# A change to a kernel

A Trainium2 kernel in raw Bass. Each change is traced through the code before it is run; then its result is given, and at the end why.

## The kernel

This version passes the check below. Parts that the changes do not touch are left out, as marked.

~~~python
from contextlib import ExitStack
import concourse.bass as bass
from concourse import mybir
ALU = mybir.AluOpType
ACT = mybir.ActivationFunctionType
AX = mybir.AxisListType
F32 = mybir.dt.float32
F32R = mybir.dt.float32r
F16 = mybir.dt.float16
BF16 = mybir.dt.bfloat16
P = 128
EPS = 1e-5
HEADS = 16
LAG = 3
DMA = 16
def at_least(eng, sem, value):
    if isinstance(value, int) and value <= 0:
        return
    eng.wait_ge(sem, value)
def xattn_ffn(nc, x, ctx, norm_g, norm_b, tnorm_g, tnorm_b, Wq, bq, Wk, bk, Wv, bv,
              U1, V1, b1, U2, V2, b2, out):
    B, T, D = x.shape
    N, L = ctx.shape[1], ctx.shape[2]
    HD = D // HEADS
    RANK, F = V1.shape
    assert D == 512 and RANK == P and HD == 32
    DC, LC, FC = D // P, L // P, F // P
    TB = 512
    TT = TB // P
    BLOCKS = B * T // TB
    PER_B = T // TB
    G = HEADS // 4
    J = 4
    KS = 3 * HD + 2
    VW = HD + 1
    HALF = HEADS // 2
    SCALE = float(HD) ** -0.5
    xf = x.rearrange("b t d -> (b t) d")
    of = out.rearrange("b t d -> (b t) d")
    with ExitStack() as stack:
        def sb(name, shape, dt=F32):
            return stack.enter_context(nc.sbuf_tensor(name, shape, dt))
        def psum(name):
            return stack.enter_context(nc.psum_tensor(name, [P, 512], F32))
        def sem(name):
            return stack.enter_context(nc.semaphore(name))
        wq = sb("wq", [P, 2, DC, D], F32R)
        u1 = sb("u1", [P, 2, DC, RANK], F32R)
        v1 = sb("v1", [P, 2, F], F32R)
        u2 = sb("u2", [P, 2, FC, RANK], F32R)
        v2 = sb("v2", [P, 2, D], F32R)
        bqs = sb("bqs", [P, DC])
        b1s = sb("b1s", [P, FC])
        q_bias = sb("q_bias", [P, DC])
# ... lines 55 to 69 stand in the diff
        kbd = sb("kbd", [P, G, J * N], F32R)
        vs = sb("vs", [N, HEADS, 3, VW], BF16)
        st1 = sb("st1", [P, TT, 6])
        mv1 = sb("mv1", [P, TT, 2])
        ln1 = sb("ln1", [P, 6, TT])
        st2 = ytmp[:, 0, 0:TT * 6].rearrange("p (t s) -> p t s", t=TT)
        mv2 = sb("mv2", [P, TT, 2])
        ln2 = sb("ln2", [P, 4, TT])
        rinv = sb("rinv", [P, 2, 2, HALF])
        mneg = ytmp[:, 1, 0:TT * HEADS].rearrange("p (t h) -> p t h", t=TT)
        msp = ytmp[:, 1, TT * HEADS:3 * TT * HEADS].rearrange("p (t h) -> p t h", t=TT)
        mrow = ytmp[0:2 * HEADS, 0, :]
        pair = [psum(f"pair{i}") for i in range(2)]
        sc = [psum(f"sc{i}") for i in range(2)]
        dv = [psum(f"dv{i}") for i in range(4)]
        k_dram = nc.dram_tensor("k_dram", (2, P, G, B, N), F32, kind="Internal").ap()
        v_dram = nc.dram_tensor("v_dram", (B, N, HEADS * 3 * VW), BF16, kind="Internal").ap()
# ... lines 87 to 96 left out
        u1_raw = stage(DC, RANK, P)
        u2_raw = stage(FC, RANK, P)
        v1_raw = x1[:, :, :].rearrange("p t d -> p (t d)")
        qflat = ql[:, :, :].rearrange("p g t -> p (g t)")
# ... lines 101 to 111 stand in the diff
        ks_in = sem("ks_in"); kbd_in = sem("kbd_in"); vs_in = sem("vs_in")
        q_in = sem("q_in"); m_in = sem("m_in")
        consts = sem("consts"); cleared = sem("cleared"); const_step = sem("const_step")
        setup_pe = sem("setup_pe"); setup_dve = sem("setup_dve"); setup_step = sem("setup_step")
# ... lines 116 to 133 stand in the diff
        Q_DMAS, K_DMAS, KBD_DMAS = 3 * J, 3 * J, J
        class Turn:
            def __init__(self, k, has_next=True, has_x=True):
                self.k, self.has_next, self.has_x = k, has_next, has_x
                if has_next:
                    p0 = PROLOGUE_PAIR + 14 * k
                    self.q, self.t2, self.pu1, self.pu2, self.t1 = p0, p0 + 4, p0 + 8, p0 + 9, p0 + 10
# ... lines 141 to 149 stand in the diff
        last = Turn(BLOCKS - 1, has_next=False, has_x=False)
        def run(eng, body):
            body(first)
# ... lines 153 to 156 left out
        T1_FIRST, Q_FIRST, T1_SECOND = 0, 4, 8
        block = stack.enter_context(nc.Block())
        @block.sync
        def _(sp):
            def tokens(ap, j):
                return ap[bass.ds(j * TB, TB), :].rearrange("(t p) d -> p t d", p=P)
# ... lines 163 to 173 left out
            def stack_q():
                for row, part in ((0, qh), (HD, ql), (2 * HD, qh)):
                    for j in range(J):
                        sp.dma_start(qs[row:row + HD, j].bitcast(F32),
                                     part[HD * j:HD * (j + 1)].bitcast(F32)).then_inc(q_in, DMA)
            def stack_max():
                for part in range(2):
# ... lines 181 to 187 stand in the diff
                sp.dma_start(dst, src).then_inc(vec_in, DMA)
            sp.dma_start(wq_raw, Wq.rearrange("(c p) n -> p c n", p=P)).then_inc(wq_in, DMA)
# ... lines 190 to 196 stand in the diff
            sp.dma_start(v1_raw, V1).then_inc(v1_in, DMA)
            for g in range(G):
# ... lines 199 to 205 stand in the diff
            sp.wait_ge(k_saved, DMA * 2 * G)
# ... lines 207 to 246 stand in the diff
            def three(o, w, m, first_pass, last_pass, names=None):
                pe.matmul(o, w(0), m(0), start=first_pass, stop=False)
                pe.matmul(o, w(0), m(1), start=False, stop=False)
                return pe.matmul(o, w(1), m(0), start=False, stop=last_pass)
            def pair_bank(use, u):
                at_least(pe, pair_lo, use - 1)
                return pair[u % 2]
            def dv_bank(use, u):
# ... lines 255 to 261 stand in the diff
                    bank = pair_bank(use + c, c)
# ... lines 263 to 277 stand in the diff
                pe.matmul(bank[:, 0:J * N], qh[:, g, P * tt:P * (tt + 1)], kbd[:, g, :],
                          start=True, stop=True).then_inc(dv_full, 1)
            def turn_max(use, blk):
                pe.wait_ge(m_lo, blk + 1)
                at_least(pe, dv_free, use - 3)
# ... lines 283 to 297 stand in the diff
                for b in range(B):
                    mm = pe.transpose(dv[c][:, N * b:N * (b + 1)], c_nrm[:, b, P * c:P * (c + 1)], ident[0:N, 0:N])
                mm.then_inc(setup_pe, 1)
            pe.wait_ge(wq_in, DMA)
            pe.wait_ge(vec_in, DMA * 7)
            for g in range(G):
                for c in range(DC):
                    mm = pe.matmul(dv[3][:, g:g + 1], wq_raw[:, c, P * g:P * (g + 1)], nb[:, c:c + 1],
                                   start=(c == 0), stop=(c == DC - 1))
            mm.then_inc(setup_pe, 1)
            pe.wait_ge(wkv_in, DMA * 2)
            pe.wait_ge(setup_dve, LC)
            for g in range(G):
                for c in range(LC):
                    mm = pe.matmul((pair + sc)[g][:, 0:B * N], wk_raw[:, c, P * g:P * (g + 1)], c_t[:, c, :],
                                   start=(c == 0), stop=(c == LC - 1))
                mm.then_inc(setup_pe, 1)
            for n, b in enumerate(reversed(range(B))):
                for c in range(LC):
                    mm = pe.matmul(dv[n][0:N, :], c_t[:, c, N * b:N * (b + 1)], wv_raw[:, c, :],
                                   start=(c == 0), stop=(c == LC - 1))
                mm.then_inc(setup_pe, 1)
# ... lines 320 to 329 stand in the diff
            for s in range(TT * G):
                max_pass(0, s)
            pe.wait_ge(norm1, TT * 2)
            turn_x(T1_SECOND)
# ... lines 334 to 347 stand in the diff
                        bank = dv_bank(t.pv + u, u)
                        if t is not first and u == 0:
                            pe.wait_ge(vs_in, DMA * k)
                        for hh in range(HALF):
                            h = HALF * half + hh
                            if tt == 0:
                                pe.wait_ge(pl_odd if h % 2 else pl_even, HALF * k + h // 2 + 1)
                            o = bank[:, VW * hh:VW * (hh + 1)]
                            w = [pw[0:N, i, TB * h + P * tt:TB * h + P * (tt + 1)] for i in range(2)]
                            terms = [(0, 0), (0, 1), (0, 2), (1, 0), (1, 1)]
# ... lines 358 to 371 stand in the diff
                    pe.wait_ge(pair_hi, t.q + G)
                    pe.wait_ge(kbd_in, DMA * KBD_DMAS * (k + 2))
                for s in range(FC + LAG):
                    if s < FC:
                        bank = sc_bank(t.v1 + s, s)
                        three(bank[:], lambda i: v1[:, i, P * s:P * (s + 1)], lambda i: mid[:, i, :],
                              True, True).then_inc(sc_full, 1)
                        if t.has_next:
                            max_pass(t.sa, s)
                    if s >= LAG:
                        f = s - LAG
# ... lines 383 to 404 stand in the diff
                act.wait_ge(pair_full, use + 1)
                if bias is None:
                    act.activation(o, pair[u % 2][:], ACT.Copy).then_inc(pair_hi, 1)
                else:
                    act.activation(o, pair[u % 2][:], ACT.Identity, bias=bias).then_inc(pair_hi, 1)
# ... lines 410 to 417 left out
            act.wait_ge(setup_dve, LC + 1)
            for g in range(G):
                high(Q_FIRST + g, g, qh[:, g, :], q_bias[:, g:g + 1])
            for c in range(DC):
# ... lines 422 to 456 stand in the diff
                        high(t.t1 + c, c, xt[:, 0, c, :])
            run(act, body)
        @block.vector
        def _(dve):
            def low(use, u, o, hi, bias=None):
                dve.wait_ge(pair_hi, use + 1)
                if bias is None:
                    dve.tensor_tensor(o, pair[u % 2][:], hi.bitcast(F32), ALU.subtract).then_inc(pair_lo, 1)
                else:
                    dve.scalar_tensor_tensor(out=o, in0=pair[u % 2][:], scalar=bias, in1=hi.bitcast(F32),
                                             op0=ALU.add, op1=ALU.subtract).then_inc(pair_lo, 1)
            def stats(src, st, mv, part, done, n):
                for tt in range(TT):
                    ins = dve.bn_stats(st[:, tt, :], src[:, tt, :])
                ins.then_inc(part, 1)
                dve.wait_ge(part, n + 1)
                dve.nop().then_inc(dve_waited, 1)
                for tt in range(TT):
                    ins = dve.bn_aggr(mv[:, tt, :], st[:, tt, :])
                ins.then_inc(done, 1)
# ... lines 477 to 482 left out
            def split_max(blk, use):
                dve.wait_ge(dv_free, use)
                hi, lo = msp[:, :, 0:HEADS], msp[:, :, HEADS:2 * HEADS]
                dve.tensor_copy(hi.bitcast(F32R), mneg).then_inc(m_hi, 1)
                dve.wait_ge(m_hi, blk + 1)
                dve.tensor_tensor(lo.bitcast(F32R), mneg, hi, ALU.subtract).then_inc(m_lo, 1)
# ... lines 489 to 499 stand in the diff
            ins.then_inc(ctx_stats, 1)
            dve.wait_ge(ctx_stats, 1)
            for b in range(B):
                ins = dve.bn_aggr(mv2[0:N, b, :], st2[0:N, b, :])
            ins.then_inc(ctx_stats, 1)
            dve.wait_ge(ctx_coef, 2)
            for b in range(B):
                ins = dve.tensor_scalar(c_nrm[:, b, :], c_raw[:, b, :], mv2[0:N, b, 0:1], ln2[0:N, 1, b:b + 1],
# ... lines 508 to 517 left out
            for c in range(DC):
                ins = dve.tensor_scalar(wq[:, 0, c, :], wq_raw[:, c, :], ng[:, c:c + 1], None, ALU.mult)
            ins.then_inc(wq_hi, 1)
            dve.wait_ge(wq_hi, 1)
            for c in range(DC):
                ins = dve.scalar_tensor_tensor(out=wq[:, 1, c, :], in0=wq_raw[:, c, :], scalar=ng[:, c:c + 1],
                                               in1=wq[:, 0, c, :].bitcast(F32), op0=ALU.mult, op1=ALU.subtract)
# ... lines 525 to 540 stand in the diff
                vf = ytmp[0:N, 1, :].rearrange("n (h d) -> n h d", h=HEADS)
                if n:
                    dve.wait_ge(v_saved, DMA * n)
                dve.wait_ge(setup_pe, LC + 1 + G + n + 1)
                dve.tensor_tensor(ytmp[0:N, 1, :], dv[n][0:N, :], bv_all, ALU.add).then_inc(m_red, 1)
                step += 1
                dve.wait_ge(m_red, step)
                for i in range(3):
                    part = vs[:, :, i, 0:HD]
                    dve.tensor_copy(part, vf).then_inc(m_red, 1)
                    step += 1
                    dve.wait_ge(m_red, step)
                    if i < 2:
                        dve.tensor_tensor(vf, vf, part, ALU.subtract).then_inc(m_red, 1)
                        step += 1
                        dve.wait_ge(m_red, step)
                dve.nop().then_inc(setup_dve, 1)
            for c in range(DC):
# ... lines 559 to 567 stand in the diff
            for c in range(DC):
# ... lines 569 to 591 stand in the diff
                        u = 2 * tt + half
                        bank = dv[u % 4][:, 0:HALF * VW].rearrange("p (h w) -> p h w", w=VW)
                        dve.wait_ge(dv_full, t.pv + u + 1)
                        dve.reciprocal(rinv[:, tt % 2, half, :], bank[:, :, HD]).then_inc(rinv_done, 1)
                        dve.wait_ge(rinv_done, 2 * TT * k + u + 1)
                        dve.tensor_tensor(
                            ytmp[:, tt % 2, 256 * half:256 * (half + 1)].rearrange("p (h d) -> p h d", d=HD),
                            bank[:, :, 0:HD],
                            rinv[:, tt % 2, half, :].unsqueeze(2).to_broadcast([P, HALF, HD]),
# ... lines 601 to 622 stand in the diff
                if t.has_next:
                    save_max(k + 1, t.mt)
# ... lines 625 to 635 stand in the diff
                mean, var = mv1[:, :, 0], mv1[:, :, 1]
                s = LN1_STEPS * n
                pool.nop().then_inc(pool_waited, 1)
                pool.tensor_scalar(ln1[:, 0, :], var, EPS, 1.0, ALU.add, ALU.mult).then_inc(ln1_step, 1)
                pool.wait_ge(ln1_step, s + 1)
                pool.tensor_tensor(ln1[:, 1, :], ln1[:, 0, :], mhalf[:], ALU.pow).then_inc(ln1_step, 1)
                pool.wait_ge(ln1_step, s + 2)
                pool.tensor_tensor(ln1[:, 2, :], var, ln1[:, 1, :], ALU.mult).then_inc(ln1_step, 1)
                pool.wait_ge(ln1_step, s + 3)
                pool.tensor_tensor(ln1[:, 3, :], ln1[:, 2, :], ln1[:, 1, :], ALU.mult).then_inc(ln1_step, 1)
                pool.wait_ge(ln1_step, s + 4)
                pool.nop().then_inc(pool_waited, 1)
                pool.tensor_scalar(ln1[:, 0, :], ln1[:, 3, :], EPS, 1.0, ALU.add, ALU.mult).then_inc(ln1_step, 1)
                pool.wait_ge(ln1_step, s + 5)
                pool.tensor_tensor(ln1[:, 2, :], ln1[:, 0, :], mhalf[:], ALU.pow).then_inc(ln1_step, 1)
                pool.wait_ge(ln1_step, s + 6)
                pool.tensor_tensor(ln1[:, 4, :], ln1[:, 1, :], ln1[:, 2, :], ALU.mult).then_inc(ln1_step, 1)
                pool.wait_ge(ln1_step, s + 7)
                pool.tensor_tensor(ln1[:, 3, :], mean, ln1[:, 4, :], ALU.mult).then_inc(ln1_step, 1)
                pool.wait_ge(ln1_step, s + 8)
                pool.nop().then_inc(pool_waited, 1)
                pool.tensor_scalar(ln1[:, 5, :], ln1[:, 3, :], -1.0, 0.0, ALU.mult, ALU.add).then_inc(ln1_step, 1)
# ... lines 658 to 664 stand in the diff
            pool.wait_ge(const_step, 1)
            pool.affine_select(out=ident[:], in_=ident[:], compare_op=ALU.not_equal, fill=1.0, base=0,
# ... lines 667 to 681 left out
            for n, (w, w_raw) in enumerate(((u1, u1_raw), (v2, v2_raw[:, 0, :]), (u2, u2_raw), (v1, v1_raw))):
                pool.wait_ge(w_hi, n + 1)
                pool.tensor_tensor(w[:, 1], w_raw, w[:, 0].bitcast(F32), ALU.subtract).then_inc(w_lo, 1)
                if n == 1:
                    pool.wait_ge(st1_done, 2)
                    coefficients1(1)
                    pool.wait_ge(pair_full, T1_FIRST + DC)
                    for tt in range(TT):
                        normalise(tt)
# ... lines 691 to 705 stand in the diff
                pool.wait_ge(ln2_step, s + 2)
                pool.tensor_tensor(ln2[:, 2, :], mv2[:, :, 0], ln2[:, 1, :], ALU.mult).then_inc(ln2_step, 1)
# ... lines 708 to 728 stand in the diff
        'L0_ffn_U1', 'L0_ffn_V1', 'L0_ffn_b1', 'L0_ffn_U2', 'L0_ffn_V2', 'L0_ffn_b2']
_CHUNKED = {'L0_xattn_norm_g', 'L0_xattn_norm_b', 'L0_xattn_tnorm_g', 'L0_xattn_tnorm_b', 'L0_xattn_bq',
# ... lines 731 to 750 left out
~~~

## The check

Each version is built for the chip and then run in the instruction-level simulator with its race detector on. The run must end, and the outputs must be finite and agree with the reference within bounds. A version can fail by a data race, a semaphore race, a deadlock, NaN or inf, wrong values, a read of memory that it has not written, or a refusal by the build. The simulator fills memory that was never written with NaN and refuses most reads of bytes that still belong to an earlier tile. The race detector takes semaphore waits and drains, with what follows from them, as order. Queue order serves between TensorE's matmuls and transposes, except in the row-tile case below; on another engine it does not order a compute instruction's write after an earlier compute instruction's read, whatever the distance. It also counts as data races, when nothing orders them, two engines on one PSUM bank and 32-partition quadrant, reads included; two matmuls from different row tiles of one tiling mode into one bank and quadrant; and two Pool instructions in which different Q7 cores both read or both write the same 16 partitions, the cores being counted from each operand's start partition. A wait on an engine's compute instruction covers its earlier compute instructions. Most reads of SBUF or PSUM bytes last written under another tensor's name are refused, padding included.

## Change 1, to the kernel above

~~~diff
--- before.py
+++ after.py
@@ -55,15 +55,15 @@
         b2_all = sb("b2_all", [P, D])
         ident = sb("ident", [P, P])
         mhalf = sb("mhalf", [P, TT])
-        xa = sb("xa", [P, TT, D])
         x1 = sb("x1", [P, TT, D])
         xn = sb("xn", [P, TT, D])
         ytmp = sb("ytmp", [P, 2, D])
         xt = sb("xt", [P, 2, DC, TB], F32R)
+        x1t = sb("x1t", [P, 2, DC, TB], F32R)
         qh = sb("qh", [P, G, TB], F32R)
         ql = sb("ql", [P, G, TB])
-        qs = sb("qs", [KS, J, G, TB], F32R)
-        pt = sb("pt", [P, 4, TB])
+        qs = sb("qs", [P, J, G, TB], F32R)
+        pt = xn[0:N]
         pw = sb("pw", [P, 2, HEADS * TB], F16)
         mid = sb("mid", [P, 2, TB], F32R)
         ks = sb("ks", [KS, J, G, N], F32R)
@@ -101,11 +101,12 @@
         c_raw = qflat[0:N, 0:B * L].rearrange("p (b l) -> p b l", b=B)
         c_nrm = qflat[0:N, B * L:2 * B * L].rearrange("p (b l) -> p b l", b=B)
         c_t = qflat[:, 2 * B * L:2 * B * L + LC * B * N].rearrange("p (c n) -> p c n", c=LC)
-        kf = pt[:, 0, 0:B * N]
-        k_hl = pt[:, 1, 0:2 * B * N].rearrange("p (i n) -> p i n", i=2)
-        bv_all = pt[0:N, 2, :]
-        ng, nb, tg, tb, bks = (pt[:, 3, 4 * i:4 * i + n] for i, n in enumerate((DC, DC, LC, LC, DC)))
-        xa_in = sem("xa_in"); x1_in = sem("x1_in"); out_done = sem("out_done")
+        vecs = 2 * B * L + LC * B * N
+        ng, nb, tg, tb, bks = (qflat[:, vecs + 4 * i:vecs + 4 * i + n] for i, n in enumerate((DC, DC, LC, LC, DC)))
+        kf = ytmp[:, 0, 0:B * N]
+        k_hl = [qs[:, g, 0:2, 0:B * N] for g in range(G)]
+        bv_all = b2_all[0:N, :]
+        x_in = sem("x_in"); x1_in = sem("x1_in"); out_done = sem("out_done")
         ctx_in = sem("ctx_in"); vec_in = sem("vec_in"); row_in = sem("row_in")
         wq_in = sem("wq_in"); wkv_in = sem("wkv_in"); v1_in = sem("v1_in"); ffn_in = sem("ffn_in")
         k_saved = sem("k_saved"); v_saved = sem("v_saved")
@@ -116,18 +117,18 @@
         ctx_stats = sem("ctx_stats"); ctx_coef = sem("ctx_coef")
         w_hi = sem("w_hi"); w_lo = sem("w_lo"); wq_hi = sem("wq_hi"); wq_lo = sem("wq_lo")
         pair_full = sem("pair_full"); pair_hi = sem("pair_hi"); pair_lo = sem("pair_lo")
-        sc_full = sem("sc_full"); sc_free = sem("sc_free")
+        sc_full = sem("sc_full"); sc_done = sem("sc_done")
         dv_full = sem("dv_full"); dv_free = sem("dv_free")
-        exp_done = sem("exp_done"); ph_done = sem("ph_done")
+        ph_odd = sem("ph_odd")
         pl_even = sem("pl_even"); pl_odd = sem("pl_odd")
         st1_part = sem("st1_part"); st1_done = sem("st1_done"); ln1_step = sem("ln1_step")
         norm1 = sem("norm1")
         rinv_done = sem("rinv_done"); x1_sum = sem("x1_sum")
         st2_part = sem("st2_part"); st2_done = sem("st2_done"); ln2_step = sem("ln2_step")
         norm2 = sem("norm2"); x1_b2 = sem("x1_b2")
-        gelu_done = sem("gelu_done"); h_hi = sem("h_hi"); h_even = sem("h_even"); h_odd = sem("h_odd")
+        h_hi = sem("h_hi"); h_even = sem("h_even"); h_odd = sem("h_odd")
         u2_done = sem("u2_done")
-        m_red = sem("m_red"); m_hi = sem("m_hi"); m_lo = sem("m_lo"); m_row = sem("m_row")
+        m_red = sem("m_red"); m_hi = sem("m_hi"); m_lo = sem("m_lo")
         dve_waited = sem("dve_waited"); pool_waited = sem("pool_waited")
         LN1_STEPS, LN2_STEPS = 9, 4
         PROLOGUE_PAIR, PROLOGUE_DV = 3 * 4, TT * G + TT
@@ -141,9 +142,10 @@
                 else:
                     p0 = PROLOGUE_PAIR + 14 * k - 4
                     self.q, self.t2, self.pu1, self.pu2, self.t1 = None, p0, p0 + 4, p0 + 5, None
-                d0 = PROLOGUE_DV + 32 * k
-                self.pv, self.sa, self.mt = d0, d0 + 8, d0 + 24
-                self.v2 = d0 + 28 if has_next else d0 + 8
+                self.pu2_before = PROLOGUE_PAIR + 14 * (k - 1) + 9
+                d0 = PROLOGUE_DV - TT + 32 * k
+                self.v2, self.pv, self.sa, self.mt = d0, d0 + 4, d0 + 12, d0 + 28
+                self.v2_last = d0 + 12
                 self.sb, self.v1 = 32 * k, 32 * k + 16
         first = Turn(0)
         last_x = Turn(BLOCKS - 2, has_x=False)
@@ -181,7 +183,7 @@
                     sp.dma_start(qs[3 * HD + part:3 * HD + part + 1].bitcast(F32)
                                  .rearrange("p j g t -> p (j g) t"),
                                  mrow[HEADS * part:HEADS * (part + 1), :]).then_inc(m_in, DMA)
-            sp.dma_start(xa[:], tokens(xf, 0)).then_inc(xa_in, DMA)
+            sp.dma_start(xn[:], tokens(xf, 0)).then_inc(x_in, DMA)
             sp.dma_start(c_raw, ctx.rearrange("b n l -> n b l")).then_inc(ctx_in, DMA)
             for dst, src in ((ng, norm_g), (nb, norm_b), (tg, tnorm_g), (tb, tnorm_b), (bqs[:], bq),
                              (bks, bk), (b1s[:], b1)):
@@ -190,7 +192,6 @@
             sp.dma_start(wk_raw, Wk.rearrange("(c p) n -> p c n", p=P)).then_inc(wkv_in, DMA)
             sp.dma_start(wv_raw, Wv.rearrange("(c p) n -> p c n", p=P)).then_inc(wkv_in, DMA)
             sp.dma_start(bv_all, bv.rearrange("(a d) -> a d", a=1).to_broadcast([N, D])).then_inc(row_in, DMA)
-            sp.dma_start(b2_all[:], b2.rearrange("(a d) -> a d", a=1).to_broadcast([P, D])).then_inc(row_in, DMA)
             sp.dma_start(u1_raw, U1.rearrange("(c p) n -> p c n", p=P)).then_inc(ffn_in, DMA)
             sp.dma_start(v2_raw[:, 0, :], V2).then_inc(ffn_in, DMA)
             sp.dma_start(u2_raw, U2.rearrange("(c p) n -> p c n", p=P)).then_inc(ffn_in, DMA)
@@ -199,7 +200,9 @@
                 sp.wait_ge(setup_dve, LC + 1 + g + 1)
                 for part in range(2):
                     sp.dma_start(k_dram[part, :, g].rearrange("p b n -> p (b n)"),
-                                 k_hl[:, part, :]).then_inc(k_saved, DMA)
+                                 k_hl[g][:, part, :].bitcast(F32)).then_inc(k_saved, DMA)
+            sp.wait_ge(pair_full, T1_FIRST + DC)
+            sp.dma_start(xn[:], tokens(xf, 1)).then_inc(x_in, DMA)
             for n, b in enumerate(reversed(range(B))):
                 sp.wait_ge(setup_dve, LC + 1 + G + n + 1)
                 sp.dma_start(v_dram[b], vs[:].rearrange("n h i w -> n (h i w)")).then_inc(v_saved, DMA)
@@ -207,40 +210,44 @@
             sp.wait_ge(cleared, 2)
             load_diagonal(0)
             load_keys(0)
-            sp.wait_ge(norm1, TT)
-            sp.dma_start(xa[:], tokens(xf, 1)).then_inc(xa_in, DMA)
+            sp.dma_start(b2_all[:], b2.rearrange("(a d) -> a d", a=1).to_broadcast([P, D])).then_inc(row_in, DMA)
             sp.wait_ge(pair_lo, Q_FIRST + G)
             stack_q()
-            sp.wait_ge(m_row, 1)
+            sp.wait_ge(dv_free, PROLOGUE_DV)
             stack_max()
             def body(t):
                 k = t.k
-                if t is first:
-                    sp.wait_ge(w_lo, 4)
-                at_least(sp, out_done, DMA * k)
-                sp.dma_start(x1[:], tokens(xf, k)).then_inc(x1_in, DMA)
                 if t is not first:
-                    sp.wait_ge(dv_full, t.pv)
+                    sp.wait_ge(dv_full, t.v2)
                     sp.dma_start(vs[:].rearrange("n h i w -> n (h i w)"),
                                  v_dram[bass.ds(k // PER_B, 1)].rearrange("b n f -> (b n) f")
                                  ).then_inc(vs_in, DMA)
                 else:
                     sp.wait_ge(v_saved, DMA * B)
-                if t.has_x:
-                    sp.wait_ge(norm1, TT * (k + 2))
-                    sp.dma_start(xa[:], tokens(xf, k + 2)).then_inc(xa_in, DMA)
-                if t.has_next:
-                    sp.wait_ge(dv_full, t.pv)
+                if t.has_next:
+                    sp.wait_ge(dv_full, t.v2)
                     load_diagonal((k + 1) // PER_B)
+                if t is first:
+                    sp.wait_ge(w_lo, 4)
+                else:
+                    sp.wait_ge(dv_free, t.v2 + TT)
+                    sp.dma_start(tokens(of, k - 1), x1[:]).then_inc(out_done, DMA)
+                    sp.wait_ge(out_done, DMA * k)
+                sp.dma_start(x1[:], tokens(xf, k)).then_inc(x1_in, DMA)
+                if t.has_next:
                     sp.wait_ge(sc_full, t.sb + HEADS)
                     load_keys((k + 1) // PER_B)
                     sp.wait_ge(pair_lo, t.q + G)
                     stack_q()
-                    sp.wait_ge(m_row, k + 2)
+                if t.has_x:
+                    sp.wait_ge(pair_full, t.t2 + DC)
+                    sp.dma_start(xn[:], tokens(xf, k + 2)).then_inc(x_in, DMA)
+                if t.has_next:
+                    sp.wait_ge(dv_free, t.mt + TT)
                     stack_max()
-                sp.wait_ge(dv_free, t.v2 + TT)
-                sp.dma_start(tokens(of, k), x1[:]).then_inc(out_done, DMA)
             run(sp, body)
+            sp.wait_ge(dv_free, last.v2_last + TT)
+            sp.dma_start(tokens(of, BLOCKS - 1), x1[:]).then_inc(out_done, DMA)
             sp.wait_ge(out_done, DMA * BLOCKS)
         @block.tensor
         def _(pe):
@@ -255,7 +262,7 @@
                 at_least(pe, dv_free, use - 3)
                 return dv[u % 4]
             def sc_bank(use, u):
-                at_least(pe, sc_free, use - 1)
+                at_least(pe, sc_done, use - 1)
                 return sc[u % 2]
             def turn_x(use):
                 for c in range(DC):
@@ -263,15 +270,15 @@
                     for tt in range(TT):
                         mm = pe.transpose(bank[:, P * tt:P * (tt + 1)], xn[:, tt, P * c:P * (c + 1)], ident[:])
                     mm.then_inc(pair_full, 1)
-            def project_q(use, g, between=None):
-                bank = pair_bank(use + g, g)
-                for c in range(DC):
-                    mm = three(bank[:], lambda i: wq[:, i, c, P * g:P * (g + 1)],
-                               lambda i: xt[:, i, c, :], c == 0, c == DC - 1)
-                    if c == DC - 1:
-                        mm.then_inc(pair_full, 1)
-                    if between:
-                        between(c)
+            def project_q(use, g, c, x_use):
+                if c == 0:
+                    pair_bank(use + g, g)
+                if g == 0:
+                    pe.wait_ge(pair_lo, x_use + c + 1)
+                mm = three(pair[g % 2][:], lambda i: wq[:, i, c, P * g:P * (g + 1)],
+                           lambda i: xt[:, i, c, :], c == 0, c == DC - 1)
+                if c == DC - 1:
+                    mm.then_inc(pair_full, 1)
             def max_pass(use, s):
                 tt, g = divmod(s, G)
                 bank = dv_bank(use + s, s)
@@ -283,15 +290,19 @@
                 for tt in range(TT):
                     mm = pe.transpose(dv[0][0:2 * HEADS, P * tt:P * (tt + 1)], msp[:, tt, :], ident[:])
                 mm.then_inc(dv_full, TT)
-            def scores(t, g, j):
-                h = J * g + j
+            def scores(t, h):
+                g, j = divmod(h, J)
                 bank = sc_bank(t.sb + h, h)
                 if h == 0:
                     pe.wait_ge(q_in, DMA * Q_DMAS * (t.k + 1))
                     pe.wait_ge(m_in, DMA * 2 * (t.k + 1))
                     pe.wait_ge(ks_in, DMA * K_DMAS * (t.k + 1))
-                pe.matmul(bank[0:N, :], ks[:, j, g, :], qs[:, j, g, :],
+                pe.matmul(bank[0:N, :], ks[:, j, g, :], qs[0:KS, j, g, :],
                           start=True, stop=True).then_inc(sc_full, 1)
+            def output_rows(use, tt):
+                bank = dv_bank(use + tt, tt)
+                three(bank[:], lambda i: mid[:, i, P * tt:P * (tt + 1)], lambda i: v2[:, i, :],
+                      True, True).then_inc(dv_full, 1)
             pe.wait_ge(consts, 1)
             pe.wait_ge(setup_step, 1)
             for c in range(LC):
@@ -320,10 +331,10 @@
             pe.wait_ge(norm1, TT)
             pe.wait_ge(setup_dve, LC + 1 + 2)
             turn_x(T1_FIRST)
-            pe.wait_ge(pair_lo, T1_FIRST + DC)
             pe.wait_ge(wq_lo, 1)
             for g in range(G):
-                project_q(Q_FIRST, g)
+                for c in range(DC):
+                    project_q(Q_FIRST, g, c, T1_FIRST)
             pe.wait_ge(pair_hi, Q_FIRST + G)
             pe.wait_ge(kbd_in, DMA * KBD_DMAS)
             pe.wait_ge(setup_dve, LC + 1 + G + B)
@@ -334,14 +345,17 @@
             turn_max(TT * G, 0)
             def body(t):
                 k = t.k
-                if t.has_next:
-                    pe.wait_ge(pair_lo, t.q)
-                    for g in range(G):
-                        project_q(t.q, g, lambda j: scores(t, g, j))
-                else:
-                    for g in range(G):
-                        for j in range(J):
-                            scores(t, g, j)
+                if t is not first:
+                    pe.wait_ge(pair_lo, t.pu2_before + 1)
+                    output_rows(t.v2, 0)
+                    output_rows(t.v2, 1)
+                for h in range(HEADS):
+                    scores(t, h)
+                    if h < 2:
+                        if t is not first:
+                            output_rows(t.v2, 2 + h)
+                    elif h < 2 + (G - 1) * DC and t.has_next:
+                        project_q(t.q, (h - 2) // DC, (h - 2) % DC, t.q - DC)
                 for tt in range(TT):
                     for half in range(2):
                         u = 2 * tt + half
@@ -358,14 +372,17 @@
                             for n, (i, v) in enumerate(terms):
                                 mm = pe.matmul(o, w[i], vs[:, h, v, :], start=(n == 0), stop=(n == len(terms) - 1))
                         mm.then_inc(dv_full, 1)
+                if t.has_next:
+                    for c in range(DC):
+                        project_q(t.q, G - 1, c, t.q - DC)
                 pe.wait_ge(norm2, TT * (k + 1))
                 turn_x(t.t2)
-                pe.wait_ge(pair_lo, t.t2 + DC)
                 if t is first:
                     pe.wait_ge(w_lo, 4)
                 bank = pair_bank(t.pu1, 0)
                 for c in range(DC):
-                    mm = three(bank[:], lambda i: u1[:, i, c, :], lambda i: xt[:, i, c, :], c == 0, c == DC - 1)
+                    pe.wait_ge(pair_lo, t.t2 + c + 1)
+                    mm = three(bank[:], lambda i: u1[:, i, c, :], lambda i: x1t[:, i, c, :], c == 0, c == DC - 1)
                 mm.then_inc(pair_full, 1)
                 pe.wait_ge(pair_lo, t.pu1 + 1)
                 if t.has_next:
@@ -383,22 +400,18 @@
                         if f == 0:
                             acc = pair_bank(t.pu2, 1)
                         pe.wait_ge(h_odd if f % 2 else h_even, FC // 2 * k + f // 2 + 1)
-                        mm = three(acc[:], lambda i: u2[:, i, f, :], lambda i: xt[:, i, f % 4, :],
+                        mm = three(acc[:], lambda i: u2[:, i, f, :], lambda i: x1t[:, i, f % 4, :],
                                    f == 0, f == FC - 1)
-                        mm.then_inc(u2_done, 1)
-                pe.wait_ge(u2_done, FC * (k + 1))
-                pe.nop().then_inc(pair_full, 1)
+                        mm.then_inc(u2_done if f < FC - 1 else pair_full, 1)
                 if t.has_next:
                     turn_max(t.mt, k + 1)
                 if t.has_x:
                     pe.wait_ge(norm1, TT * (k + 3))
                     turn_x(t.t1)
-                pe.wait_ge(pair_lo, t.pu2 + 1)
-                for tt in range(TT):
-                    bank = dv_bank(t.v2 + tt, tt)
-                    three(bank[:], lambda i: mid[:, i, P * tt:P * (tt + 1)], lambda i: v2[:, i, :],
-                          True, True).then_inc(dv_full, 1)
             run(pe, body)
+            pe.wait_ge(pair_lo, last.pu2 + 1)
+            for tt in range(TT):
+                output_rows(last.v2_last, tt)
         @block.scalar
         def _(act):
             def high(use, u, o, bias=None):
@@ -422,35 +435,39 @@
                 high(T1_SECOND + c, c, xt[:, 0, c, :])
             def body(t):
                 k = t.k
-                for g in range(G):
-                    for j in range(J):
-                        h = J * g + j
-                        act.wait_ge(sc_full, t.sb + h + 1)
-                        at_least(act, pl_odd if h % 2 else pl_even, HALF * k + (h - 4) // 2 + 1)
-                        act.activation(pt[0:N, h % 4, :], sc[h % 2][0:N, :], ACT.Exp).then_inc(exp_done, 1)
-                        act.wait_ge(exp_done, HEADS * k + h + 1)
-                        act.nop().then_inc(sc_free, 1)
-                    if t.has_next:
+                for h in range(HEADS):
+                    act.wait_ge(sc_full, t.sb + h + 1)
+                    at_least(act, pl_odd if h % 2 else pl_even, HALF * k + (h - 4) // 2 + 1)
+                    ins = act.activation(pt[:, h % 4, :], sc[h % 2][0:N, :], ACT.Exp)
+                    if h % 2 == 0:
+                        ins = act.activation(pw[0:N, 0, TB * h:TB * (h + 1)], sc[0][0:N, :], ACT.Exp)
+                    ins.then_inc(sc_done, 1)
+                    if t.has_next and h > 2 and (h - 2) % DC == DC - 1:
+                        g = (h - 2) // DC
                         if g == 0:
                             act.wait_ge(q_in, DMA * Q_DMAS * (k + 1))
                         high(t.q + g, g, qh[:, g, :], q_bias[:, g:g + 1])
+                if t.has_next:
+                    high(t.q + G - 1, G - 1, qh[:, G - 1, :], q_bias[:, G - 1:G])
                 act.wait_ge(ln2_step, LN2_STEPS * (k + 1))
                 for tt in range(TT):
                     act.activation(xn[:, tt, :], x1[:, tt, :], ACT.Identity, bias=ln2[:, 3, tt:tt + 1],
                                    scale=ln2[:, 1, tt:tt + 1]).then_inc(norm2, 1)
                 for c in range(DC):
-                    high(t.t2 + c, c, xt[:, 0, c, :])
+                    high(t.t2 + c, c, x1t[:, 0, c, :])
                 high(t.pu1, 0, mid[:, 0, :])
                 if t.has_next:
                     act.wait_ge(q_in, DMA * Q_DMAS * (k + 2))
                 for f in range(FC):
                     act.wait_ge(sc_full, t.v1 + f + 1)
                     if f >= 4:
-                        act.wait_ge(h_odd if f % 2 else h_even, FC // 2 * k + (f - 4) // 2 + 1)
-                    act.activation(ql[:, f % 4, :], sc[f % 2][:], ACT.Gelu_apprx_tanh,
-                                   bias=b1s[:, f:f + 1]).then_inc(gelu_done, 1)
-                    act.wait_ge(gelu_done, FC * k + f + 1)
-                    act.nop().then_inc(sc_free, 1)
+                        act.wait_ge(u2_done, (FC - 1) * k + f - 3)
+                    ins = act.activation(ql[:, f % 4, :], sc[f % 2][:], ACT.Gelu_apprx_tanh,
+                                         bias=b1s[:, f:f + 1])
+                    if f % 2 == 0:
+                        ins = act.activation(x1t[:, 0, f % 4, :], sc[0][:], ACT.Gelu_apprx_tanh,
+                                             bias=b1s[:, f:f + 1])
+                    ins.then_inc(sc_done, 1)
                 high(t.pu2, 1, mid[:, 0, :])
                 if t.has_x:
                     for c in range(DC):
@@ -489,11 +506,9 @@
             def save_max(blk, use):
                 at_least(dve, m_in, DMA * 2 * blk)
                 dve.wait_ge(dv_full, use + TT)
-                dve.tensor_copy(mrow, dv[0][0:2 * HEADS, :]).then_inc(m_row, 1)
-                dve.wait_ge(m_row, blk + 1)
-                dve.nop().then_inc(dv_free, TT)
-            dve.wait_ge(xa_in, DMA)
-            stats(xa, st1, mv1, st1_part, st1_done, 0)
+                dve.tensor_copy(mrow, dv[0][0:2 * HEADS, :]).then_inc(dv_free, TT)
+            dve.wait_ge(x_in, DMA)
+            stats(xn, st1, mv1, st1_part, st1_done, 0)
             dve.wait_ge(ctx_in, DMA)
             for b in range(B):
                 ins = dve.bn_stats(st2[0:N, b, :], c_raw[:, b, :])
@@ -525,16 +540,14 @@
             ins.then_inc(wq_lo, 1)
             for g in range(G):
                 dve.wait_ge(setup_pe, LC + 1 + g + 1)
-                if g:
-                    dve.wait_ge(k_saved, DMA * 2 * g)
+                dve.wait_ge(setup_dve, LC + 1 + g)
                 dve.tensor_scalar(kf, (pair + sc)[g][:, 0:B * N], bks[:, g:g + 1], SCALE,
                                   ALU.add, ALU.mult).then_inc(m_red, 1)
                 dve.wait_ge(m_red, 2 * g + 1)
-                dve.tensor_copy(k_hl[:, 0, :].bitcast(F32R), kf).then_inc(m_red, 1)
+                dve.tensor_copy(k_hl[g][:, 0, :], kf).then_inc(m_red, 1)
                 dve.wait_ge(m_red, 2 * g + 2)
-                dve.tensor_tensor(k_hl[:, 1, :].bitcast(F32R), kf, k_hl[:, 0, :],
-                                  ALU.subtract).then_inc(setup_dve, 1)
-            dve.wait_ge(row_in, DMA * 2)
+                dve.tensor_tensor(k_hl[g][:, 1, :], kf, k_hl[g][:, 0, :].bitcast(F32), ALU.subtract).then_inc(setup_dve, 1)
+            dve.wait_ge(row_in, DMA)
             dve.wait_ge(cleared, 3)
             step = 2 * G
             for n, b in enumerate(reversed(range(B))):
@@ -559,9 +572,9 @@
                 low(T1_FIRST + c, c, xt[:, 1, c, :], xt[:, 0, c, :])
             for g in range(G):
                 low(Q_FIRST + g, g, ql[:, g, :].bitcast(F32R), qh[:, g, :], q_bias[:, g:g + 1])
-            dve.wait_ge(xa_in, DMA * 2)
+            dve.wait_ge(x_in, DMA * 2)
             dve.wait_ge(norm1, TT)
-            stats(xa, st1, mv1, st1_part, st1_done, 1)
+            stats(xn, st1, mv1, st1_part, st1_done, 1)
             for s in range(TT * G):
                 reduce_max(0, s)
             split_max(0, TT * G)
@@ -569,23 +582,28 @@
                 low(T1_SECOND + c, c, xt[:, 1, c, :], xt[:, 0, c, :])
             save_max(0, TT * G)
             dve.wait_ge(w_lo, 4)
+            def output_rows(blk, use, tt):
+                if tt == 0:
+                    dve.wait_ge(x1_b2, TT * (blk + 1))
+                dve.wait_ge(dv_full, use + tt + 1)
+                dve.tensor_tensor(x1[:, tt, :], dv[tt][:], x1[:, tt, :], ALU.add).then_inc(dv_free, 1)
             def body(t):
                 k = t.k
-                for g in range(G):
-                    for j in range(J):
-                        h = J * g + j
-                        dve.wait_ge(exp_done, HEADS * k + h + 1)
+                if t is not first:
+                    output_rows(k - 1, t.v2, 0)
+                    output_rows(k - 1, t.v2, 1)
+                for h in range(HEADS):
+                    if h < 2 and t is not first:
+                        output_rows(k - 1, t.v2, 2 + h)
+                    if h % 2:
+                        dve.wait_ge(sc_done, t.sb + h + 1)
                         hi, lo = (pw[0:N, i, TB * h:TB * (h + 1)] for i in range(2))
-                        dve.tensor_copy(hi, pt[0:N, h % 4, :]).then_inc(ph_done, 1)
-                        if h % 2:
-                            dve.wait_ge(ph_done, HEADS * k + h + 1)
-                            dve.tensor_tensor(lo, pt[0:N, h % 4, :], hi, ALU.subtract).then_inc(pl_odd, 1)
-                    if t.has_next:
+                        dve.tensor_copy(hi, pt[:, h % 4, :]).then_inc(ph_odd, 1)
+                        dve.wait_ge(ph_odd, HALF * k + h // 2 + 1)
+                        dve.tensor_tensor(lo, pt[:, h % 4, :], hi, ALU.subtract).then_inc(pl_odd, 1)
+                    if t.has_next and h > 2 and (h - 2) % DC == DC - 1:
+                        g = (h - 2) // DC
                         low(t.q + g, g, ql[:, g, :].bitcast(F32R), qh[:, g, :], q_bias[:, g:g + 1])
-                    if t.has_x and g == G - 2:
-                        dve.wait_ge(xa_in, DMA * (k + 3))
-                        dve.wait_ge(norm1, TT * (k + 2))
-                        stats(xa, st1, mv1, st1_part, st1_done, k + 2)
                 dve.wait_ge(x1_in, DMA * (k + 1))
                 for tt in range(TT):
                     for half in range(2):
@@ -601,22 +619,44 @@
                             ALU.mult).then_inc(dv_free, 1)
                     dve.wait_ge(dv_free, t.pv + 2 * tt + 2)
                     dve.tensor_tensor(x1[:, tt, :], x1[:, tt, :], ytmp[:, tt % 2, :], ALU.add).then_inc(x1_sum, 1)
-                dve.wait_ge(x1_sum, TT * (k + 1))
-                stats(x1, st2, mv2, st2_part, st2_done, k)
+                    dve.wait_ge(x1_sum, TT * k + tt + 1)
+                    ins = dve.bn_stats(st2[:, tt, :], x1[:, tt, :])
+                ins.then_inc(st2_part, 1)
+                dve.wait_ge(st2_part, k + 1)
+                dve.nop().then_inc(dve_waited, 1)
+                for tt in range(TT):
+                    ins = dve.bn_aggr(mv2[:, tt, :], st2[:, tt, :])
+                ins.then_inc(st2_done, 1)
+                if t.has_next:
+                    low(t.q + G - 1, G - 1, ql[:, G - 1, :].bitcast(F32R), qh[:, G - 1, :], q_bias[:, G - 1:G])
                 for c in range(DC):
-                    low(t.t2 + c, c, xt[:, 1, c, :], xt[:, 0, c, :])
+                    low(t.t2 + c, c, x1t[:, 1, c, :], x1t[:, 0, c, :])
                 low(t.pu1, 0, mid[:, 1, :], mid[:, 0, :])
                 for f in range(FC):
-                    dve.wait_ge(gelu_done, FC * k + f + 1)
-                    if f >= 4:
-                        dve.wait_ge(u2_done, FC * k + f - 3)
-                    dve.tensor_copy(xt[:, 0, f % 4, :], ql[:, f % 4, :]).then_inc(h_hi, 1)
+                    if f % 2:
+                        dve.wait_ge(sc_done, t.v1 + f + 1)
+                        if f >= 4:
+                            dve.wait_ge(u2_done, (FC - 1) * k + f - 3)
+                        dve.tensor_copy(x1t[:, 0, f % 4, :], ql[:, f % 4, :]).then_inc(h_hi, 1)
                     if t.has_next:
                         reduce_max(t.sa, f)
-                    if f % 2 == 0:
-                        dve.wait_ge(h_hi, FC * k + f + 1)
-                        dve.tensor_tensor(xt[:, 1, f % 4, :], ql[:, f % 4, :], xt[:, 0, f % 4, :].bitcast(F32),
-                                          ALU.subtract).then_inc(h_even, 1)
+                    if f % 2:
+                        dve.wait_ge(h_hi, FC // 2 * k + f // 2 + 1)
+                        dve.tensor_tensor(x1t[:, 1, f % 4, :], ql[:, f % 4, :], x1t[:, 0, f % 4, :].bitcast(F32),
+                                          ALU.subtract).then_inc(h_odd, 1)
+                    if t.has_x:
+                        if f == 4:
+                            dve.wait_ge(x_in, DMA * (k + 3))
+                        if 4 <= f < 4 + TT:
+                            ins = dve.bn_stats(st1[:, f - 4, :], xn[:, f - 4, :])
+                        if f == 4 + TT - 1:
+                            ins.then_inc(st1_part, 1)
+                        if f == 4 + TT:
+                            dve.wait_ge(st1_part, k + 3)
+                            dve.nop().then_inc(dve_waited, 1)
+                            for tt in range(TT):
+                                ins = dve.bn_aggr(mv1[:, tt, :], st1[:, tt, :])
+                            ins.then_inc(st1_done, 1)
                 if t.has_next:
                     split_max(k + 1, t.sa + TT * G)
                 low(t.pu2, 1, mid[:, 1, :], mid[:, 0, :])
@@ -625,11 +665,9 @@
                 if t.has_x:
                     for c in range(DC):
                         low(t.t1 + c, c, xt[:, 1, c, :], xt[:, 0, c, :])
-                dve.wait_ge(x1_b2, TT * (k + 1))
-                for tt in range(TT):
-                    dve.wait_ge(dv_full, t.v2 + tt + 1)
-                    dve.tensor_tensor(x1[:, tt, :], dv[tt % 4][:], x1[:, tt, :], ALU.add).then_inc(dv_free, 1)
             run(dve, body)
+            for tt in range(TT):
+                output_rows(BLOCKS - 1, last.v2_last, tt)
         @block.gpsimd
         def _(pool):
             def coefficients1(n):
@@ -658,7 +696,7 @@
                 pool.wait_ge(ln1_step, s + 9)
             def normalise(tt):
                 pool.nop().then_inc(pool_waited, 1)
-                pool.tensor_scalar(xn[:, tt, :], xa[:, tt, :], ln1[:, 4, tt:tt + 1], ln1[:, 5, tt:tt + 1],
+                pool.tensor_scalar(xn[:, tt, :], xn[:, tt, :], ln1[:, 4, tt:tt + 1], ln1[:, 5, tt:tt + 1],
                                    ALU.mult, ALU.add).then_inc(norm1, 1)
             pool.memset(mhalf[:], -0.5)
             pool.memset(ident[:], 0.0).then_inc(const_step, 1)
@@ -691,15 +729,12 @@
             def body(t):
                 k = t.k
                 for h in range(0, HEADS, 2):
-                    pool.wait_ge(ph_done, HEADS * k + h + 1)
+                    pool.wait_ge(sc_done, t.sb + h + 1)
                     hi, lo = (pw[0:N, i, TB * h:TB * (h + 1)] for i in range(2))
-                    pool.tensor_tensor(lo, pt[0:N, h % 4, :], hi, ALU.subtract).then_inc(pl_even, 1)
-                if t.has_x:
-                    pool.wait_ge(st1_done, k + 3)
-                    coefficients1(k + 2)
+                    pool.tensor_tensor(lo, pt[:, h % 4, :], hi, ALU.subtract).then_inc(pl_even, 1)
                 pool.wait_ge(st2_done, k + 1)
+                pool.nop().then_inc(pool_waited, 1)
                 s = LN2_STEPS * k
-                pool.nop().then_inc(pool_waited, 1)
                 pool.tensor_scalar(ln2[:, 0, :], mv2[:, :, 1], EPS, 1.0, ALU.add, ALU.mult).then_inc(ln2_step, 1)
                 pool.wait_ge(ln2_step, s + 1)
                 pool.tensor_tensor(ln2[:, 1, :], ln2[:, 0, :], mhalf[:], ALU.pow).then_inc(ln2_step, 1)
@@ -708,21 +743,22 @@
                 pool.wait_ge(ln2_step, s + 3)
                 pool.nop().then_inc(pool_waited, 1)
                 pool.tensor_scalar(ln2[:, 3, :], ln2[:, 2, :], -1.0, 0.0, ALU.mult, ALU.add).then_inc(ln2_step, 1)
-                pool.wait_ge(norm2, TT * (k + 1))
-                chores = [("b2", tt) for tt in range(TT)] + ([("ln", tt) for tt in range(TT)] if t.has_x else [])
                 for n in range(FC // 2):
-                    f = 2 * n + 1
-                    pool.wait_ge(h_hi, FC * k + f + 1)
-                    pool.tensor_tensor(xt[:, 1, f % 4, :], ql[:, f % 4, :], xt[:, 0, f % 4, :].bitcast(F32),
-                                       ALU.subtract).then_inc(h_odd, 1)
-                    if n < len(chores):
-                        what, tt = chores[n]
-                        if what == "b2":
-                            pool.tensor_tensor(x1[:, tt, :], x1[:, tt, :], b2_all[:], ALU.add).then_inc(x1_b2, 1)
-                        else:
-                            if tt == 0:
-                                pool.wait_ge(pair_full, t.t2 + DC)
-                            normalise(tt)
+                    f = 2 * n
+                    pool.wait_ge(sc_done, t.v1 + f + 1)
+                    pool.tensor_tensor(x1t[:, 1, f % 4, :], ql[:, f % 4, :], x1t[:, 0, f % 4, :].bitcast(F32),
+                                       ALU.subtract).then_inc(h_even, 1)
+                    if n < TT:
+                        if n == 0:
+                            pool.wait_ge(norm2, TT * (k + 1))
+                            if t is first:
+                                pool.wait_ge(row_in, DMA * 2)
+                        pool.tensor_tensor(x1[:, n, :], x1[:, n, :], b2_all[:], ALU.add).then_inc(x1_b2, 1)
+                    elif t.has_x:
+                        if n == TT:
+                            pool.wait_ge(st1_done, k + 3)
+                            coefficients1(k + 2)
+                        normalise(n - TT)
             run(pool, body)
 _INS = ['x', 'ctx_768', 'L0_xattn_norm_g', 'L0_xattn_norm_b', 'L0_xattn_tnorm_g', 'L0_xattn_tnorm_b',
         'L0_xattn_Wq', 'L0_xattn_bq', 'L0_xattn_Wk', 'L0_xattn_bk', 'L0_xattn_Wv', 'L0_xattn_bv',
~~~

### Trace

1. Hunks in order.
 - Buffers: `xa` goes, `x1t` is new, `qs` grows to P rows, `pt = xn[0:N]`.
 - Setup aliases: `ng`…`bks` move into `qflat`, `kf` to `ytmp[:, 0]`, `k_hl` into `qs`, `bv_all` into `b2_all`.
 - Semaphores: `sc_done` and `ph_odd` replace `sc_free`, `exp_done`, `ph_done`, `gelu_done`; `m_row` goes, and Sync waits on `dv_free` in its place. `x_in` replaces `xa_in`.
 - Turn: `v2` moves to the head of the next turn; `pu2_before` and `v2_last` are new.
 - Sync: x loads go into `xn`, b2 loads later, the output store moves to the next turn.
 - Tensor: `project_q` per c, `output_rows`, waits per c, `u2_done` for f < FC-1 only.
 - Scalar: a second Exp/Gelu for even indices writes the high part.
 - Vector: odd high parts only, inline `bn_stats` for x1 and for xn, output rows deferred.
 - Pool: even low parts, in-place `normalise`, b2 and normalise chores.

2. `kf` in `ytmp[:, 0]`: does it overwrite context statistics still in use? `st2[0:N]` is read by the context `bn_aggr`, whose `ctx_stats` increment feeds the coefficients that `dve.wait_ge(ctx_coef, 2)` needs. For g ≥ 1, `dve.wait_ge(setup_dve, LC + 1 + g)` covers the previous g's read of `kf`. This is ordered.

3. `k_hl[g]` in `qs[:, g, 0:2]`: each g has its own bytes, which is why the per-g `k_saved` wait could go. `sp.wait_ge(k_saved, DMA * 2 * G)` precedes `stack_q()`. Closed.

4. `bv_all` in `b2_all`: the b2 load follows the loop waiting for `setup_dve` up to LC+1+G+B, after every bias add. `row_in` reaches 16, then 32, with no two loads in flight, and Pool waits for 32 in the first turn. Good.

5. The vectors end at `vecs + 20` in `qflat` (2048 elements). B, L and N are not printed, so the total cannot be formed. The readers of `nb` and `bks` (PE, DVE) finish before `low(Q_FIRST...)` writes `ql`, through `setup_pe` and `m_red`.

6. `xn` now has five uses. First load, stats, `normalise` in place, `turn_x(T1_FIRST)`; the second load waits for `pair_full` T1_FIRST+DC. In turn k, Exp writes `pt` after `sc_full`, and the scores follow the preceding `turn_x` on PE. ACT overwrites `xn` after `ln2_step`; that Pool result follows the even subtractions and, through `st2_done`, DVE's odd ones. The next load waits for `pair_full` t.t2+DC. The in-place normalise waits for `st1_done`. So the sharing is ordered.

7. Scores with k = 0: h = 0 waits `sc_full` 1, writes `pt[:, 0]` and `pw` high, and sets `sc_done` 1 on the second activation. h = 1 gives 2, with DVE copying the high part. h = 4 needs `pl_even` 1, so slot 0 is free. At h = 15, `pl_odd` 6 frees slot 3. `sc_done` rises 16 for scores and 16 for gelu, matching `t.sb` and `t.v1`. Projection runs at h = 2..13, and high and low at h = 5, 9, 13. No cycle shows.

8. DV numbering: `d0 = PROLOGUE_DV - 4 + 32k`, so turn 0 starts `pv` at PROLOGUE_DV, then 8 + 16 + 4 reaches `v2` of turn 1. The tail uses d0+12. Consistent.

9. Hidden layer: `u2_done` counts 15 a turn, and f ≥ 4 waits 15k+f-3, so matmul f-4 is complete. PE waits `h_even` or `h_odd`, so the readers of `ql` slot f%4 are finished as well. Closed by `(FC - 1) * k + f - 3`.

10. The inline `bn_stats` of x1: where does `st2` live? The unchanged line says `st2 = ytmp[:, 0, 0:TT * 6]...`, so row tt occupies columns 6tt..6tt+5 of `ytmp[:, 0]`. The old code ran `stats(x1, st2, ...)` after the whole loop, when `ytmp` held nothing needed. Now it runs inside the loop, whose product goes to `ytmp[:, tt % 2, 256 * half:...]`.
 - tt = 0: products fill `ytmp[:, 0, 0:512]`, x1 is summed, then stats go to columns 0..5.
 - tt = 1: products fill `ytmp[:, 1]`; stats go to columns 6..11 of `ytmp[:, 0]`.
 - tt = 2: half 0 writes `ytmp[:, 0, 0:256]`, which covers columns 0..11. Both earlier stats rows are replaced by attention outputs. Stats of tt = 2 then go to columns 12..17.
 - tt = 3: products fill `ytmp[:, 1]`; stats go to columns 18..23.
 Afterwards `bn_aggr(mv2[:, 0, :], st2[:, 0, :])` reads six attention values of tt = 2, head 0, dims 0..5, and tt = 1 reads dims 6..11.

11. Is this first a data race? The tt = 0 stats precede tt = 1's `x1_sum`, for which DVE itself waits. The tt = 1 stats precede tt = 2's reciprocal, whose `rinv_done` DVE waits for before the product. Waits cover earlier instructions, so the overwrite is ordered. `st2_part` orders the aggregate. The bytes are all written, under the same tensor's name. No race and no unwritten read: the contents are simply wrong.

12. What follows numerically? `bn_aggr` takes counts, means and squared-deviation sums that are now signed attention values. The Trainium skill does not say the record's layout, but with counts read from the data or fixed, a signed entry enters the variance without being a square. Over 128 partitions, two tiles and every turn, some `mv2[:, :, 1]` should lie below -EPS. Pool then computes `(var + EPS)` and raises it with `mhalf` = -0.5 under `ALU.pow`: a negative base with a fractional power gives NaN. It enters `ln2[:, 1]`, then `xn` by the activation's scale, then x1t and the outputs.

13. Remaining places: `mneg` in `ytmp[:, 1]` is written in the f loop after the aggregate, and `mrow` after it too. The output rows wait for `x1_b2` and `dv_full`; the x1 reload waits for `out_done`. `output_rows` reads `mid` after `pair_lo` pu2_before+1. No fault is seen. Lines 667–681 are left out, so the clears there are not judged.

14. Weighing: the one certain fault is the overwrite of `st2` rows 0 and 1 at tt = 2, on every schedule and already in the first turn. It is ordered, so the detector should be silent, and the result is garbage statistics. Negative variances under the power -0.5 make NaN the expected first sign; finite wrong values are the alternative should every garbage variance come out positive.

Verdict before the run: it produces NaN or inf (chance of passing: 4 in 100).

### Result

The version deadlocked.

~~~text
DeadlockException: Deadlock detected!
simulate(): machine quiescent with 23 timeline(s) still parked — deadlock:
  core 0 I-3292: parked on SemWait { wait: SyncWait { sync_type: semaphore, id: 129, ant_name: Some("pair_full"), wait_mode: sem_ge_imm, wait_value: Some(3), wait_reg: None }, receive_overhead_ns: 8 }
  core 0 I-398: parked on SemWait { wait: SyncWait { sync_type: semaphore, id: 131, ant_name: Some("pair_lo"), wait_mode: sem_ge_imm, wait_value: Some(1), wait_reg: None }, receive_overhead_ns: 29 }
  core 0 I-4095: parked on SemWait { wait: SyncWait { sync_type: semaphore, id: 111, ant_name: Some("v_saved"), wait_mode: sem_ge_imm, wait_value: Some(16), wait_reg: None }, receive_overhead_ns: 11 }
[cut]
~~~

## Trying a fix

The printed waits (23 are parked; the rest is cut) close a cycle. `pair_full` >= 3 is `high` at c = 2; `pair_lo` >= 1 is `pair_bank` at c = 2 of `turn_x(T1_FIRST)`. DVE gives that count only in `low(T1_FIRST + c, ...)`, after the V loop, where n = 1 waits for `v_saved` >= 16. The change put `sp.wait_ge(pair_full, T1_FIRST + DC)` before the stores raising `v_saved`, so SP waits for 4 while two transposes are done. A repair must issue the V stores first; after the `b2_all` load, the key loads also go ahead of the wait. Behind this lies step 10's overwrite: `st2` rows 0 and 1 are lost at tt = 2. In-turn statistics need bytes free until `bn_aggr`; `xn` is free after the scores and costs no space.

~~~diff
--- before.py
+++ after.py
@@ -74,4 +74,5 @@
         ln1 = sb("ln1", [P, 6, TT])
         st2 = ytmp[:, 0, 0:TT * 6].rearrange("p (t s) -> p t s", t=TT)
+        x1_st = xn[:, 0, 0:TT * 6].rearrange("p (t s) -> p t s", t=TT)
         mv2 = sb("mv2", [P, TT, 2])
         ln2 = sb("ln2", [P, 4, TT])
@@ -202,6 +203,4 @@
                     sp.dma_start(k_dram[part, :, g].rearrange("p b n -> p (b n)"),
                                  k_hl[g][:, part, :].bitcast(F32)).then_inc(k_saved, DMA)
-            sp.wait_ge(pair_full, T1_FIRST + DC)
-            sp.dma_start(xn[:], tokens(xf, 1)).then_inc(x_in, DMA)
             for n, b in enumerate(reversed(range(B))):
                 sp.wait_ge(setup_dve, LC + 1 + G + n + 1)
@@ -212,4 +211,6 @@
             load_keys(0)
             sp.dma_start(b2_all[:], b2.rearrange("(a d) -> a d", a=1).to_broadcast([P, D])).then_inc(row_in, DMA)
+            sp.wait_ge(pair_full, T1_FIRST + DC)
+            sp.dma_start(xn[:], tokens(xf, 1)).then_inc(x_in, DMA)
             sp.wait_ge(pair_lo, Q_FIRST + G)
             stack_q()
@@ -621,10 +622,10 @@
                     dve.tensor_tensor(x1[:, tt, :], x1[:, tt, :], ytmp[:, tt % 2, :], ALU.add).then_inc(x1_sum, 1)
                     dve.wait_ge(x1_sum, TT * k + tt + 1)
-                    ins = dve.bn_stats(st2[:, tt, :], x1[:, tt, :])
+                    ins = dve.bn_stats(x1_st[:, tt, :], x1[:, tt, :])
                 ins.then_inc(st2_part, 1)
                 dve.wait_ge(st2_part, k + 1)
                 dve.nop().then_inc(dve_waited, 1)
                 for tt in range(TT):
-                    ins = dve.bn_aggr(mv2[:, tt, :], st2[:, tt, :])
+                    ins = dve.bn_aggr(mv2[:, tt, :], x1_st[:, tt, :])
                 ins.then_inc(st2_done, 1)
                 if t.has_next:
~~~

SP now reaches every V store before it waits for the transposes, so DVE can leave the V loop and free the pair banks. The new `xn` view is written only after `dv_full` t.pv+2, behind PE's waits for every `pl_even` and `pl_odd`, and ACT overwrites it only after `st2_done` and `ln2_step`. No count or space total changes. The left-out staging and clearing lines, and later turns never yet run, remain the main risk. Chance of passing: 77 in 100.

The patched version passed the check.

The run confirms that both repairs together pass; neither was tested alone, and the patched version was not run on a chip. The ring is cured; the second `xn` load gives up its place ahead of the V stores and the diagonal, key and `b2_all` loads. Three statements were false. The printed waits do not close the cycle by themselves: Sync's wait for `pair_full` >= 4 is not among the printed ones and is read from the code, while the printed `pair_full` >= 3 is the Scalar engine's, held up by the ring but no link of it. Further, "two transposes are done" should read two banks of `TT` transposes each, and "must issue the V stores first" is too strong, since running `low(T1_FIRST + c, ...)` before the V loop likely serves too.

## Why change 1 failed

The deciding rule comes from the code: each engine's stream runs in order and blocks at a wait, so a wait holds up every DMA issue written behind it. Before the change the V stores preceded any such wait on Sync, so the same Vector order was safe. The Trainium skill's page "Debugging Trainium Hangs" names unsatisfiable semaphore waits as a cause, so a chip would hang too (not run).

The trace in hindsight. Step 6 went wrong: "the second load waits for `pair_full` T1_FIRST+DC" was checked only as protection for `xn`. What that wait holds up behind it on Sync was assumed harmless, although the very next printed lines are the `v_dram` stores. Step 7's "No cycle shows" covered only the turn body; no step ran the prologue across engines.

The finding of steps 10 and 11, the `st2` rows overwritten in `ytmp[:, 0]`, still follows from the code, but the failing run stopped before any turn and never showed it. The patched version keeps the in-turn rows in `xn` through `x1_st`, so it lacks that fault; no run shows what the overwrite alone would have done. Step 12's NaN stays a guess, and step 14 was wrong to call this overwrite the one certain fault: the prologue hangs before any turn can reach it.

To carry over. When a wait is inserted into an engine's stream, or moved within it, list everything that stands behind it and check whether the producer of the awaited count needs any of it, directly or through other engines, in the prologue as well as in the turns.
